# A change to a kernel

A Trainium2 kernel in raw Bass. Each change is traced through the code before it is run; then its result is given, and at the end why.

## The inputs

From the reference program:

~~~python
kernel_name = 'mk_xattn_ffn_d4_seqx_r8_f9d2dc'
~~~

The reference program's inputs, by name, type and shape:

~~~text
x: float32 [16, 128, 256]
ctx_2048: float32 [16, 128, 256]
fside_S2_0: float32 [128]
mask_SxS2_bc0: bool [128, 128]
mask_BxS2_bk0: bool [16, 128]
L0_xattn_Wq: float32 [256, 256]
L0_xattn_bq: float32 [256]
L0_xattn_Wk: float32 [64, 256]
L0_xattn_bk: float32 [64]
L0_xattn_Wv: float32 [64, 256]
L0_xattn_bv: float32 [64]
L0_xattn_Wo: float32 [256, 256]
L0_xattn_bo: float32 [256]
L0_ffn_w_gate: float32 [1024, 256]
L0_ffn_w_up: float32 [1024, 256]
L0_ffn_w_down: float32 [256, 1024]
L1_xattn_k: float32 [16, 256]
L1_ffn_w_norm: float32 [256]
L1_ffn_w_router: float32 [256, 32]
L1_ffn_w_gate: float32 [32, 256, 176]
L1_ffn_w_up: float32 [32, 256, 176]
L1_ffn_w_down: float32 [32, 176, 256]
L1_ffn_sw_gate: float32 [256, 704]
L1_ffn_sw_up: float32 [256, 704]
L1_ffn_sw_down: float32 [704, 256]
L1_ffn_w_shared_gate: float32 [256, 1]
L2_xattn_Wq: float32 [256, 256]
L2_xattn_Wk: float32 [64, 256]
L2_xattn_Wv: float32 [64, 256]
L2_xattn_Wfc: float32 [256, 256]
L2_xattn_bfc: float32 [256]
L2_ffn_Wr: float32 [16, 256]
L2_ffn_bias: float32 [16]
L2_ffn_Wg: float32 [16, 256, 128]
L2_ffn_Wu: float32 [16, 256, 128]
L2_ffn_Wd: float32 [16, 128, 256]
L2_ffn_sWg: float32 [256, 128]
L2_ffn_sWu: float32 [256, 128]
L2_ffn_sWd: float32 [128, 256]
L3_ffn_gate_kernel: float32 [256, 8]
L3_ffn_wi_0: float32 [8, 256, 256]
L3_ffn_wi_1: float32 [8, 256, 256]
L3_ffn_wo: float32 [8, 256, 256]
~~~

## The kernel

This version passes the check below. Parts that the changes do not touch are left out, as marked.

~~~python
from contextlib import ExitStack, contextmanager
import numpy as np
import concourse.bass as bass
from concourse import mybir
P = 128
B = 16
T = B * P
D = 256
KC = D // P
H, HD = 32, 8
G = 8
R = H // G
# ... lines 13 to 53 left out
def after(t, n):
    return not isinstance(t, int) or t >= n
def ahead(t, n, total=B):
    return not isinstance(t, int) or t + n < total
EPS_Q = float(np.float32(1e-5))
FF = 1024
# ... lines 60 to 64 left out
class Core:
    def __init__(self, nc, ctx, dram):
# ... lines 67 to 85 left out
        self.identb = self.sb("identb", [P, P], BF16)
        self.head_of_row = self.sb("head_of_row", [P, R])
# ... lines 88 to 91 left out
        self.ctxT = self.sb("ctxT_all", [P, KC, B, P], F32, self.early)
# ... lines 93 to 129 left out
def load_inputs(core):
    nc, dram = core.nc, core.dram
    with core.stage() as st:
        const = core.sem("load_const", st)
        x_in = [core.sem(f"x_in{n}", st) for n in range(B // X_PART)]
        band = core.sb("load_band", [P, 4, R], F32, st)
# ... lines 136 to 143 left out
        def _(pool):
            pool.memset(core.minus_half[:, :], -0.5).then_inc(const, 1)
            pool.memset(core.ident[:, :], 0.0).then_inc(const, 1)
            pool.memset(core.identb[:, :], 0.0).then_inc(const, 1)
            pool.wait_ge(const, 3)
            for m in (core.ident, core.identb):
# ... lines 150 to 153 left out
            pool.affine_select(out=band[:, :, :].rearrange("p g r -> p (g r)"), in_=band[:, :, :].rearrange("p g r -> p (g r)"), compare_op=ALU.is_ge, fill=0.0, base=0,
                               pattern=[[-HD, P // HD]], channel_multiplier=1).then_inc(const, 1)
            pool.wait_ge(const, 7)
            pool.affine_select(out=band[:, :, :].rearrange("p g r -> p (g r)"), in_=band[:, :, :].rearrange("p g r -> p (g r)"), compare_op=ALU.is_ge, fill=0.0, base=HD - 1,
                               pattern=[[HD, P // HD]], channel_multiplier=-1).then_inc(const, 1)
        @block.vector
        def _(dve):
# ... lines 161 to 164 left out
            dve.tensor_copy(core.same_block[:, :].rearrange("p (h i) -> p h i", i=HD),
                            band[:, :, :].rearrange("p g r -> p (g r)").unsqueeze(2).broadcast_to([P, P // HD, HD]))
            dve.drain()
            for rows, width in ((core.head_of_row, HD), (core.odd_head_of_row, 16)):
# ... lines 169 to 174 left out
def load_ahead(core, sp):
    for n, key in enumerate(("l0f_wg", "l0f_wu", "l0f_wd")):
        sp.dma_start(core.ffn_raw[n][:, :], core.dram[key]).then_inc(core.ffn_in[n], 16)
    sp.dma_start(core.had[:, :], core.dram["had"]).then_inc(core.had_in, 16)
    for c in range(KC):
        sp.dma_start(core.ctxT[:, c, :, :], core.dram["ctxT"][:, :, c, :].rearrange("b p t -> p b t"))\
# ... lines 181 to 183 left out
def hold_experts(core, name, ctx):
    E, FE = EXPERTS[name]
    FCH = min(FE, P)
    core.experts[name] = (core.sb(f"{name}_w_gu_all", [P, E * KC * 2 * FE], F32, ctx),
                          core.sb(f"{name}_w_d_all", [FCH, E * (FE // FCH) * D], F32, ctx))
def load_experts(core, sp, name):
    w_gu_all, w_d_all = core.experts[name]
    E = EXPERTS[name][0]
# ... lines 192 to 194 left out
def gqa_attention(core, name, w, masked):
    nc, dram = core.nc, core.dram
    with core.stage() as st:
# ... lines 198 to 201 left out
        wq, wk, wo = (sb(n, [P, KC, D]) for n in ("wq", "wk", "wo"))
        wv = sb("wv", [P, KC, G * HD])
        bias_o = sb("bias_o", [P, D])
        if masked:
            bias_q, bias_k = sb("bias_q", [P, KC]), sb("bias_k", [P, KC])
            bias_v = sb("bias_v", [P, G * HD])
            pad_u8, pair_u8 = sb("pad_u8", [P, T], U8), sb("pair_u8", [P, P], U8)
            pad_neg, pair_neg = sb("pad_neg", [P, T], BF16), sb("pair_neg", [P, P], BF16)
            mask = [sb(f"mask{u}", [P, P], BF16) for u in range(2)]
        ctxT = [sb(f"ctxT{u}", [P, KC, P]) for u in range(2)]
        xn = sb("xn", [P, D])
        xnT = sb("xnT", [P, KC, P])
        qT, kT = [sb(f"qT{u}", [P, KC, P]) for u in range(2)], sb("kT", [P, KC, P])
        k_head = [sb(f"k_head{u}", [P, KC, R, P]) for u in range(2)]
        v_aug = [sb(f"v_aug{u}", [P, G, 32]) for u in range(2)]
        neg_max = sb("neg_max", [P, 4, R])
        prob = [sb(f"prob{s}", [P, W4]) for s in range(8)]
        probT = [sb(f"probT{s}", [P, W4]) for s in range(8)]
        o_sb = [sb(f"o_sb{c}", [P, W4]) for c in range(2)]
        recip = sb("recip", [P, R, 4])
        attn = [sb(f"attn{u}", [P, D]) for u in range(2)]
        attnT = sb("attnT", [P, KC, P])
        y_sb = sb("y_sb", [P, D])
        ps_s = [core.ps(f"{name}_ps_s{s}", [P, W4], F32, st) for s in range(4)]
# ... lines 226 to 236 stand in the diff
        rstd_done = sem("rstd_done")
        block = st.enter_context(nc.Block())
        @block.sync
        def _(sp):
            def load_ctx(b, u):
                sp.dma_start(ctxT[u][:, :, :], dram["ctxT"][bass.ds(b, 1)].rearrange("a p c t -> p (a c) t"))\
                  .then_inc(ctx_in[u], 16)
            load_ctx(0, 0)
            for buf, key in ((wq, "wq"), (wk, "wk"), (wv, "wv"), (wo, "wo")):
                sp.dma_start(buf[:, :, :], dram[w[key]]).then_inc(w_in, 16)
            sp.dma_start(bias_o[:, :], dram[w["bo"]].partition_broadcast(P)).then_inc(w_in, 16)
            if masked:
                sp.dma_start(bias_q[:, :], dram[w["bq"]]).then_inc(w_in, 16)
                sp.dma_start(bias_k[:, :], dram[w["bk"]]).then_inc(w_in, 16)
                sp.dma_start(bias_v[:, :], dram[w["bv"]].partition_broadcast(P)).then_inc(w_in, 16)
                sp.dma_start(pair_u8[:, :], dram["pair_mask"]).then_inc(w_in, 16)
                sp.dma_start(pad_u8[:, :], dram["pad_mask"].partition_broadcast(P)).then_inc(w_in, 16)
            load_ctx(1, 1)
            if masked:
                load_ahead(core, sp)
            with sp.Fori(0, (B - 2) // 2) as i:
                for u in range(2):
                    sp.wait_ge(v_put, i * 2 + u + 1)
                    load_ctx(i * 2 + u + 2, u)
            if not masked:
                load_experts(core, sp, "l2f")
        @block.gpsimd
        def _(pool):
            all_rstd(pool, core, rstd_done)
            for u in range(2):
                pool.memset(v_aug[u][:, :, :], 0.0).then_inc(const_done, 1)
            pool.wait_ge(const_done, 2)
            for u in range(2):
                pool.memset(v_aug[u][:, :, HD], 1.0).then_inc(const_done, 1)
            if masked:
                pool.wait_ge(w_in, 16 * n_loads)
                pool.tensor_scalar(pair_neg[:, :], pair_u8[:, :], NEG, 1.0, ALU.mult, ALU.mult)
                pool.tensor_scalar(pad_neg[:, :], pad_u8[:, :], NEG, 1.0, ALU.mult, ALU.mult)
                pool.drain()
            def spread(b, u):
                if after(b, 2):
                    pool.wait_ge(s_put, b * G - G)
# ... lines 279 to 285 stand in the diff
                                       core.head_of_row[:, :].unsqueeze(2).broadcast_to([P, R, P]), ALU.mult)\
                        .then_inc(k_spread, 1)
            over_tiles(pool, spread)
        @block.vector
        def _(dve):
            def xn_of(b):
                if after(b, 1):
                    dve.wait_ge(xnT_put, b)
# ... lines 294 to 300 stand in the diff
                    dve.tensor_tensor(v_aug[u][:, :, 0:HD], psv, bias_v[:, :].rearrange("p (g d) -> p g d", g=G),
                                      ALU.add).then_inc(v_done, 1)
                else:
                    dve.tensor_copy(v_aug[u][:, :, 0:HD], psv).then_inc(v_done, 1)
            def find_max(b, c, j):
                n = b * G + 4 * c + j
                dve.wait_ge(s_put, n + 1)
                dve.tensor_reduce(neg_max[:, j, :], ps_s[j][:, :].rearrange("p (r k) -> p r k", r=R),
                                  AX.X, ALU.max, negate=True).then_inc(max_done, 1)
            def copy_probT(b, c, j):
                n = b * G + 4 * c + j
                dve.wait_ge(t_put, n + 1)
                if after(b, 1) and j == 0:
                    dve.wait_ge(pv_put, b * 2 + c - 1)
                dve.tensor_copy(probT[4 * c + j][:, :], ps_t[j % 2][:, :]).then_inc(t_done, 1)
            def weigh(b, u, c):
                dve.wait_ge(r_put, b * 2 + c + 1)
                o = ps_o[:, :].rearrange("p (r g e) -> p r g e", r=R, g=4)
                dve.reciprocal(recip[:, :, :], o[:, :, :, HD])
                dve.drain()
                if c == 0 and after(b, 2):
                    dve.wait_ge(a_put, b - 1)
                dve.tensor_tensor(attn[u][:, c * P:c * P + P].rearrange("p (g r d) -> p r g d", g=4, r=R),
                                  o[:, :, :, 0:HD], recip[:, :, :].unsqueeze(3).broadcast_to([P, R, 4, HD]),
                                  ALU.mult).then_inc(attn_done, 1)
            def add_to_x(b):
                dve.wait_ge(y_put, b + 1)
                dve.tensor_tensor(y_sb[:, :], ps_io[:, D:2 * D], bias_o[:, :], ALU.add).then_inc(y_read, 1)
                dve.drain()
# ... lines 330 to 365 stand in the diff
        def _(act):
# ... lines 367 to 389 stand in the diff
                if after(b, 1):
                    act.wait_ge(t_put, n - 7)
                for r in range(R):
                    last = act.activation(prob[4 * c + j][:, r * P:r * P + P], ps_s[j][:, r * P:r * P + P], ACT.Exp,
                                          bias=neg_max[:, j, r:r + 1])
                last.then_inc(exp_done, 1)
            def copy_o(b, c):
                act.wait_ge(pv_put, b * 2 + c + 1)
# ... lines 398 to 431 stand in the diff
                pe.wait_ge(xn_done, b + 1)
# ... lines 433 to 466 stand in the diff
                        pe.wait_ge(exp_done, b * G + 4 * c + j - 3)
                    pe.matmul(ps_s[j][:, :], qT[u][rows, c, :], k_head[u][rows, c, :, :].rearrange("p r k -> p (r k)"),
                              start=not masked, stop=True).then_inc(s_put, 1)
            def turn_prob(b, c, j):
                n = b * G + 4 * c + j
                pe.wait_ge(exp_done, n + 1)
                if c or j >= 2 or after(b, 1):
                    pe.wait_ge(t_done, n - 1)
                for r in range(R):
                    last = pe.transpose(ps_t[j % 2][:, r * P:r * P + P], prob[4 * c + j][:, r * P:r * P + P],
                                        core.ident[:, :])
                last.then_inc(t_put, 1)
            def weigh_values(b, c, u):
                pe.wait_ge(t_done, b * G + 4 * c + 4)
                if c == 0:
                    pe.wait_ge(v_done, b + 1)
                if c or after(b, 1):
                    pe.wait_ge(attn_done, b * 2 + c)
                for j in range(4):
                    last = pe.matmul(ps_o[32 * j:32 * j + 32, :], v_aug[u][:, 4 * c + j, :], probT[4 * c + j][:, :],
                                     start=True, stop=True)
                last.then_inc(pv_put, 1)
            def turn_o(b, c):
                pe.wait_ge(o_done, b * 2 + c + 1)
                for r in range(R):
                    last = pe.transpose(ps_o[:, r * P:r * P + P], o_sb[c][:, r * P:r * P + P], core.ident[:, :])
                last.then_inc(r_put, 1)
            def turn_attn(b, u):
# ... lines 495 to 502 stand in the diff
            def project_out(b):
                pe.wait_ge(a_done, b + 1)
                for c in range(KC):
# ... lines 506 to 545 stand in the diff
            project_out(B - 1)
def channel_attention(core, name):
    nc, dram = core.nc, core.dram
    CH, CD = 8, 16
    with core.stage() as st:
        def sb(n, shape, dt=F32):
            return core.sb(f"{name}_{n}", shape, dt, st)
        def sem(n):
            return core.sem(f"{name}_{n}", st)
        ctxT = [sb(f"ctxT{u}", [P, KC, P]) for u in range(2)]
        ctx = [sb(f"ctx{u}", [P, D]) for u in range(2)]
        xn = [sb(f"xn{u}", [P, D]) for u in range(2)]
        q_head = [sb(f"q_head{u}", [P, 2, D]) for u in range(2)]
        v_aug = [sb(f"v_aug{u}", [P, KC, CH, 32]) for u in range(2)]
        neg_max = sb("neg_max", [P, 4, 2])
# ... lines 561 to 565 left out
        ps_s = [core.ps(f"{name}_ps_s{s}", [P, W4], F32, st) for s in range(4)]
# ... lines 567 to 569 left out
        (const_done, xn_done, q_spread, v_done, s_put, max_done, exp_done, t_put, t_done_v, t_done_a, pv_put, o_done,
         r_put, attn_done, a_put, x_done) = (sem(n) for n in (
             "const_done", "xn_done", "q_spread", "v_done", "s_put", "max_done", "exp_done", "t_put",
             "t_done_v", "t_done_a", "pv_put", "o_done", "r_put", "attn_done", "a_put", "x_done"))
        ctx_in = [sem(f"ctx_in{u}") for u in range(2)]
        rstd_done = sem("rstd_done")
        block = st.enter_context(nc.Block())
        def ctx_loaded(eng, b, u):
            eng.wait_ge(ctx_in[u], (b - u) * 16 + 32)
        @block.sync
        def _(sp):
            def load_ctx(b, u):
                sp.dma_start(ctxT[u][:, :, :], dram["ctxT"][bass.ds(b, 1)].rearrange("a p c t -> p (a c) t"))\
                  .then_inc(ctx_in[u], 16)
                sp.dma_start(ctx[u][:, :], dram["ctx"][bass.ds(b, 1)].rearrange("a p d -> p (a d)"))\
                  .then_inc(ctx_in[u], 16)
            load_ctx(0, 0)
            load_ctx(1, 1)
            with sp.Fori(0, (B - 2) // 2) as i:
                for u in range(2):
                    sp.wait_ge(s_put, i * (2 * CH) + (u + 1) * CH)
                    sp.wait_ge(v_done, i * 2 + u + 1)
# ... lines 592 to 594 left out
        def _(pool):
            all_rstd(pool, core, rstd_done)
            for u in range(2):
                pool.memset(v_aug[u][:, :, :, :], 0.0).then_inc(const_done, 1)
            pool.wait_ge(const_done, 2)
            for u in range(2):
                pool.memset(v_aug[u][:, :, :, CD], 1.0).then_inc(const_done, 1)
            def spread(b, u):
                pool.wait_ge(xn_done, b + 1)
                if after(b, 2):
                    pool.wait_ge(s_put, b * CH - CH)
                pool.tensor_tensor(q_head[u][:, :, :], xn[u][:, :].unsqueeze(1).broadcast_to([P, 2, D]),
                                   core.odd_head_of_row[:, :].unsqueeze(2).broadcast_to([P, 2, D]), ALU.mult)\
# ... lines 608 to 610 left out
        def _(dve):
            def xn_of(b, u):
                if after(b, 2):
                    dve.wait_ge(q_spread, b - 1)
                normalise(dve, core, xn[u][:, :], b).then_inc(xn_done, 1)
            def find_max(b, c, j):
                dve.wait_ge(s_put, b * CH + 4 * c + j + 1)
                dve.tensor_reduce(neg_max[:, j, :], ps_s[j][:, :].rearrange("p (r k) -> p r k", r=2),
                                  AX.X, ALU.max, negate=True).then_inc(max_done, 1)
            def copy_probT(b, c, j):
                dve.wait_ge(t_put, b * CH + 4 * c + j + 1)
                if after(b, 1):
                    dve.wait_ge(pv_put, b * 2 + c - 1)
                dve.tensor_copy(probT[4 * c + j][:, :], ps_t[j % 2][:, :]).then_inc(t_done_v, 1)
            def weigh(b, u, c):
                dve.wait_ge(r_put, b * 2 + c + 1)
                o = ps_o[:, :].rearrange("p (m h e) -> p m h e", m=2, h=4)
                dve.reciprocal(recip[:, :, :], o[:, :, :, CD])
                dve.drain()
                if c == 0 and after(b, 2):
                    dve.wait_ge(a_put, b - 1)
                out = attn[u][:, :, :].rearrange("p m (h two d) -> p m h two d", two=2, d=CD)
                dve.tensor_tensor(out[:, :, :, c, :], o[:, :, :, 0:CD],
                                  recip[:, :, :].unsqueeze(3).broadcast_to([P, 2, 4, CD]), ALU.mult).then_inc(attn_done, 1)
            def add_to_x(b):
                dve.wait_ge(a_put, b + 1)
                dve.tensor_tensor(core.xt(b), core.xt(b), ps_out[:, :], ALU.add).then_inc(x_done, 1)
                dve.drain()
                row_stats(dve, core, b)
            def batch(b, u):
                for c in range(2):
                    if c == 0 and ahead(b, 1):
                        xn_of(b + 1, 1 - u)
                    find_max(b, c, 0)
                    find_max(b, c, 1)
                    before = (b, 0) if c else (b - 1, 1)
                    if c or after(b, 1):
                        copy_probT(*before, 1)
                    find_max(b, c, 2)
                    find_max(b, c, 3)
                    if c == 0 and after(b, 2):
                        add_to_x(b - 2)
                    if c or after(b, 1):
                        copy_probT(*before, 3)
                    if after(b, 1):
                        weigh(b - 1, 1 - u, c)
            dve.wait_ge(rstd_done, 1)
            xn_of(0, 0)
            over_tiles(dve, batch)
            copy_probT(B - 1, 1, 1)
            copy_probT(B - 1, 1, 3)
            weigh(B - 1, 1, 0)
            add_to_x(B - 2)
            weigh(B - 1, 1, 1)
            add_to_x(B - 1)
            finish_stats(dve, core)
        @block.scalar
        def _(act):
            def values(b, u):
                ctx_loaded(act, b, u)
                if after(b, 2):
                    act.wait_ge(pv_put, b * 2 - 2)
                act.activation(v_aug[u][:, :, :, 0:CD], ctxT[u][:, :, :].rearrange("p c (h d) -> p c h d", h=CH),
                               ACT.Copy).then_inc(v_done, 1)
            def exps(b, c, j):
                n = b * CH + 4 * c + j
                act.wait_ge(max_done, n + 1)
                if after(b, 1):
                    act.wait_ge(t_put, n - 7)
                for m in range(2):
                    last = act.activation(prob[4 * c + j][:, m * D:m * D + D], ps_s[j][:, m * D:m * D + D], ACT.Exp,
                                          bias=neg_max[:, j, m:m + 1])
                last.then_inc(exp_done, 1)
            def copy_probT(b, c, j):
                act.wait_ge(t_put, b * CH + 4 * c + j + 1)
                if after(b, 1):
                    act.wait_ge(pv_put, b * 2 + c - 1)
                act.activation(probT[4 * c + j][:, :], ps_t[j % 2][:, :], ACT.Copy).then_inc(t_done_a, 1)
            def copy_o(b, c):
                act.wait_ge(pv_put, b * 2 + c + 1)
                if after(b, 1):
                    act.wait_ge(r_put, b * 2 + c - 1)
                act.activation(o_sb[c][:, :], ps_o[:, :], ACT.Copy).then_inc(o_done, 1)
            def batch(b, u):
                for c in range(2):
                    before = (b, 0) if c else (b - 1, 1)
                    exps(b, c, 0)
                    if c or after(b, 1):
                        copy_probT(*before, 0)
                    exps(b, c, 1)
                    exps(b, c, 2)
                    if c or after(b, 1):
                        copy_probT(*before, 2)
                    exps(b, c, 3)
                    if after(b, 1):
                        copy_o(b - 1, c)
                    if c == 1 and ahead(b, 1):
                        values(b + 1, 1 - u)
            act.wait_ge(const_done, 4)
# ... lines 710 to 716 left out
        def _(pe):
            def scores(b, c, u):
                if c == 0:
                    ctx_loaded(pe, b, u)
                    pe.wait_ge(q_spread, b + 1)
                for m in range(2):
                    for j in range(4):
                        rows = slice(32 * j, 32 * j + 32)
                        if m == 0 and (c or after(b, 1)):
                            pe.wait_ge(exp_done, b * CH + 4 * c + j - 3)
                        mm = pe.matmul(ps_s[j][:, m * D:m * D + D], q_head[u][rows, c, m * P:m * P + P], ctx[u][rows, :],
                                       start=True, stop=True)
                        if m:
                            mm.then_inc(s_put, 1)
            def turn_prob(b, c, j):
                n = b * CH + 4 * c + j
                pe.wait_ge(exp_done, n + 1)
                if c or j >= 2 or after(b, 1):
                    pe.wait_ge((t_done_a, t_done_v)[j % 2], b * 4 + 2 * c + j // 2)
                for m in range(2):
                    for k in range(2):
                        last = pe.transpose(ps_t[j % 2][:, k * D + m * P:k * D + m * P + P],
                                            prob[4 * c + j][:, m * D + k * P:m * D + k * P + P], core.ident[:, :])
                last.then_inc(t_put, 1)
            def weigh_values(b, c, u):
                pe.wait_ge(t_done_a, b * 4 + 2 * c + 2)
                pe.wait_ge(t_done_v, b * 4 + 2 * c + 2)
                if c == 0:
                    pe.wait_ge(v_done, b + 1)
                if c or after(b, 1):
                    pe.wait_ge(attn_done, b * 2 + c)
                for k in range(2):
                    for j in range(4):
                        last = pe.matmul(ps_o[32 * j:32 * j + 32, :], v_aug[u][:, k, 2 * j + c, :],
                                         probT[4 * c + j][:, k * D:k * D + D], start=(k == 0), stop=(k == 1))
                last.then_inc(pv_put, 1)
            def turn_o(b, c):
                pe.wait_ge(o_done, b * 2 + c + 1)
                for m in range(2):
                    last = pe.transpose(ps_o[:, m * P:m * P + P], o_sb[c][:, m * P:m * P + P], core.ident[:, :])
                last.then_inc(r_put, 1)
            def turn_attn(b, u):
                pe.wait_ge(attn_done, b * 2 + 2)
                if after(b, 1):
                    pe.wait_ge(x_done, b)
                for m in range(2):
                    last = pe.transpose(ps_out[:, m * P:m * P + P], attn[u][:, m, :], core.ident[:, :])
                last.then_inc(a_put, 1)
            def batch(b, u):
                for c in range(2):
# ... lines 767 to 769 left out
                    before = (b, 0) if c else (b - 1, 1)
# ... lines 771 to 790 left out
def hadamard_ffn(core, name):
    nc, dram = core.nc, core.dram
    with core.stage() as st:
# ... lines 794 to 798 left out
        wq = [sb(f"w_int{n}", [P, KC * FF], BF16) for n in range(3)]
# ... lines 800 to 828 left out
        (const_done, sum_done, mean_put, scale_done, w_rounded, w_done, xq_done, deq_done, xqT_put, xqT_done, gate_put,
         up_put, silu_done, prod_done, mixed_done, mixT_put, mixT_done, had_put, b_scale, round_done, hq_done,
         hqT_put, hqT_done, y_put, x_done) = (sem(n) for n in (
# ... lines 832 to 837 left out
        def _(pool):
            all_rstd(pool, core, rstd_done)
            pool.memset(ones[:, :], 1.0).then_inc(const_done, 1)
            pool.memset(magic[:, :], MAGIC).then_inc(const_done, 1)
# ... lines 842 to 854 left out
        def _(dve):
# ... lines 856 to 864 left out
            def clip_weights():
                for n in range(3):
# ... lines 867 to 869 left out
                    dve.tensor_scalar(wq[n][:, :], raw[n][:, :], MAGIC, None, ALU.subtract).then_inc(w_done, 1)
# ... lines 871 to 909 left out
            def add_to_x(t, u):
                dve.wait_ge(y_put, t + 1)
                dve.scalar_tensor_tensor(out=core.xt(t), in0=ps_y, scalar=b_deq[u][:, :], in1=core.xt(t),
                                         op0=ALU.mult, op1=ALU.add).then_inc(x_done, 1)
                dve.drain()
                row_stats(dve, core, t)
# ... lines 916 to 936 left out
        def _(act):
            def copy_xqT(t, u):
# ... lines 939 to 941 left out
                act.activation(xqT[u][:, :, :].rearrange("p c t -> p (c t)"), ps_xqT, ACT.Copy).then_inc(xqT_done, 1)
# ... lines 943 to 948 left out
            def copy_mixedT(t, half):
# ... lines 950 to 952 left out
                act.activation(mixedT[:, half * W4:half * W4 + W4], ps_t[:, :], ACT.Copy).then_inc(mixT_done, 1)
# ... lines 954 to 959 left out
            def copy_hqT(t, half):
                act.wait_ge(hqT_put, 2 * t + half + 1)
                if after(t, 1) and half == 0:
                    act.wait_ge(y_put, t)
                act.activation(hqT[:, half * W4:half * W4 + W4], ps_hqT, ACT.Copy).then_inc(hqT_done, 1)
# ... lines 965 to 975 left out
            act.wait_ge(const_done, 2)
# ... lines 977 to 989 left out
        def _(pe):
# ... lines 991 to 1041 left out
            def down(t):
# ... lines 1043 to 1047 left out
                last.then_inc(y_put, 1)
# ... lines 1049 to 1061 left out
            pe.wait_ge(const_done, 2)
# ... lines 1063 to 1077 left out
def gated_long_conv(core, name):
# ... lines 1079 to 1081 left out
    with core.stage() as st:
# ... lines 1083 to 1086 left out
        ctxT, taps = core.ctxT, core.taps
# ... lines 1088 to 1093 left out
        ctx_in = [sem(f"ctx_in{r}") for r in range(RING)]
        rstd_done = sem("rstd_done")
        with ExitStack() as ph:
# ... lines 1097 to 1103 left out
            def _(sp):
                def load(b, r):
                    if after(b, RING):
                        sp.wait_ge(skipped, b - (RING - 1))
                    sp.dma_start(ctx[r][:, :], dram["ctx"][bass.ds(b, 1)].rearrange("a p d -> p (a d)"))\
                      .then_inc(ctx_in[r], 16)
# ... lines 1110 to 1114 left out
            def _(dve):
                dve.wait_ge(rstd_done, 1)
                dve.wait_ge(core.conv_in, 64)
                def gate(b, r):
                    u = r % 2
                    if after(b, 2):
                        dve.wait_ge(xnT_put, b - 1)
                    normalise(dve, core, xn[u][:, :], b).then_inc(xn_done, 1)
                    dve.drain()
                    dve.wait_ge(ctx_in[r], (b - r) * (16 // RING) + 16)
# ... lines 1125 to 1140 left out
            def _(act):
                def tile(b, u):
                    act.wait_ge(xnT_put, b + 1)
                    act.activation(vT[:, :, bass.ds(b, 1), :].rearrange("p c a t -> p c (a t)"),
                                   ps[u][:, 0:D].rearrange("p (c t) -> p c t", c=KC), ACT.Copy).then_inc(xnT_done, 1)
                over_tiles(act, tile)
            @block.tensor
            def _(pe):
                def tile(b, u):
                    pe.wait_ge(xn_done, b + 1)
# ... lines 1151 to 1241 left out
def moe_ffn(core, name, E, K, FE, capacity=None, shared=0, rms=False, biased=False, renorm=False, top_softmax=False,
# ... lines 1243 to 1250 left out
    with core.stage() as st:
# ... lines 1252 to 1266 left out
        before, onesb = sb("before", [P, P], BF16), sb("onesb", [P, P], BF16)
# ... lines 1268 to 1296 left out
        if biased:
            bias = sb("bias", [P, E])
# ... lines 1299 to 1888 left out
STAGES = {
# ... lines 1890 to 1895 left out
    "L0A": lambda core: gqa_attention(core, "l0a", dict(
        wq="l0a_wq", wk="l0a_wk", wv="l0a_wv", wo="l0a_wo", bq="l0a_bq", bk="l0a_bk", bv="l0a_bv", bo="l0a_bo"), True),
    "L2A": lambda core: gqa_attention(core, "l2a", dict(
        wq="l2a_wq", wk="l2a_wk", wv="l2a_wv", wo="l2a_wo", bo="l2a_bo"), False),
# ... lines 1900 to 1903 left out
        core = Core(nc, ctx, dram)
        core.out = out
# ... lines 1906 to 1980 left out
~~~

## The check

Each version is built for the chip and then run in the instruction-level simulator with its race detector on. The run must end, and the outputs must be finite and agree with the reference within bounds. A version can fail by a data race, a semaphore race, a deadlock, NaN or inf, wrong values, a read of memory that it has not written, or a refusal by the build. The simulator fills memory that was never written with NaN and refuses most reads of bytes that still belong to an earlier tile.

## Change 1, to the kernel above

~~~diff
--- before.py
+++ after.py
@@ -226,11 +226,11 @@
         ps_t = [core.ps(f"{name}_ps_t{s}", [P, W4], F32, st) for s in range(2)]
         ps_o = core.ps(f"{name}_ps_o", [P, W4], F32, st)
         ps_io = core.ps(f"{name}_ps_io", [P, W4], F32, st)
-        (w_in, const_done, mask_done, xn_done, xnT_put, xnT_done, qk_put, qk_done,
+        (w_in, const_done, mask_done, xn_done, xnT_put, xnT_done, q_put, q_done, k_put, k_done,
          k_spread, v_put, v_done, s_put, max_done, exp_done, t_put, t_done, pv_put, o_done, r_put, attn_done,
          a_put, a_done, y_put, y_read) = (sem(n) for n in (
-             "w_in", "const_done", "mask_done", "xn_done", "xnT_put", "xnT_done", "qk_put",
-             "qk_done", "k_spread", "v_put", "v_done", "s_put", "max_done", "exp_done", "t_put", "t_done",
+             "w_in", "const_done", "mask_done", "xn_done", "xnT_put", "xnT_done", "q_put", "q_done",
+             "k_put", "k_done", "k_spread", "v_put", "v_done", "s_put", "max_done", "exp_done", "t_put", "t_done",
              "pv_put", "o_done", "r_put", "attn_done", "a_put", "a_done", "y_put", "y_read"))
         ctx_in = [sem(f"ctx_in{u}") for u in range(2)]
         n_loads = 10 if masked else 5
@@ -279,7 +279,7 @@
                 if masked:
                     pool.tensor_tensor(mask[u][:, :], pair_neg[:, :], pad_neg[:, bass.ds(b * P, P)], ALU.add)\
                         .then_inc(mask_done, 1)
-                pool.wait_ge(qk_done, b * 4 + 4)
+                pool.wait_ge(k_done, b * 2 + 2)
                 for c in range(KC):
                     pool.tensor_tensor(k_head[u][:, c, :, :],
                                        kT[:, c:c + 1, :].broadcast_to([P, R, P]),
@@ -294,7 +294,7 @@
                 normalise(dve, core, xn[:, :], b).then_inc(xn_done, 1)
             def values(b, u):
                 dve.wait_ge(v_put, b + 1)
-                psv = ps_io[:, 0:G * HD].rearrange("p (g d) -> p g d", g=G)
+                psv = ps_io[:, D:D + G * HD].rearrange("p (g d) -> p g d", g=G)
                 if after(b, 2):
                     dve.wait_ge(pv_put, b * 2 - 2)
                 if masked:
@@ -330,36 +330,50 @@
                 dve.tensor_tensor(core.xt(b), core.xt(b), y_sb[:, :], ALU.add)
                 dve.drain()
                 row_stats(dve, core, b)
+            def copy_attnT(b):
+                dve.wait_ge(a_put, b + 1)
+                if after(b, 1):
+                    dve.wait_ge(y_put, b)
+                dve.tensor_copy(attnT[:, :, :].rearrange("p c t -> p (c t)"), ps_io[:, 0:D]).then_inc(a_done, 1)
             def batch(b, u):
-                for c in range(2):
-                    if c == 0 and ahead(b, 1):
-                        xn_of(b + 1)
-                    for j in range(4):
-                        find_max(b, c, j)
-                    before = (b, 0) if c else (b - 1, 1)
-                    if c or after(b, 1):
-                        copy_probT(*before, 0)
-                        copy_probT(*before, 1)
-                    if c == 0 and after(b, 2):
-                        add_to_x(b - 2)
-                    if c or after(b, 1):
-                        copy_probT(*before, 2)
-                        copy_probT(*before, 3)
-                    if c == 1 and ahead(b, 1):
-                        values(b + 1, 1 - u)
-                    if after(b, 1):
-                        weigh(b - 1, 1 - u, c)
+                if after(b, 2):
+                    weigh(b - 2, u, 1)
+                if ahead(b, 1):
+                    xn_of(b + 1)
+                for j in range(4):
+                    find_max(b, 0, j)
+                if after(b, 1):
+                    copy_probT(b - 1, 1, 0)
+                    copy_probT(b - 1, 1, 1)
+                if ahead(b, 1):
+                    values(b + 1, 1 - u)
+                if after(b, 2):
+                    copy_attnT(b - 2)
+                if after(b, 1):
+                    copy_probT(b - 1, 1, 2)
+                    copy_probT(b - 1, 1, 3)
+                if after(b, 2):
+                    add_to_x(b - 2)
+                if after(b, 1):
+                    weigh(b - 1, 1 - u, 0)
+                for j in range(4):
+                    find_max(b, 1, j)
+                for j in range(4):
+                    copy_probT(b, 0, j)
             dve.wait_ge(rstd_done, 1)
             xn_of(0)
             dve.wait_ge(w_in, 16 * n_loads)
             dve.wait_ge(const_done, 4)
             values(0, 0)
             over_tiles(dve, batch)
+            weigh(B - 2, 0, 1)
             for j in range(4):
                 copy_probT(B - 1, 1, j)
+            copy_attnT(B - 2)
+            add_to_x(B - 2)
             weigh(B - 1, 1, 0)
-            add_to_x(B - 2)
             weigh(B - 1, 1, 1)
+            copy_attnT(B - 1)
             add_to_x(B - 1)
             finish_stats(dve, core)
         @block.scalar
@@ -367,23 +381,29 @@
             def copy_xnT(b):
                 act.wait_ge(xnT_put, b + 1)
                 if after(b, 1):
-                    act.wait_ge(qk_put, b)
+                    act.wait_ge(q_put, b)
                 act.activation(xnT[:, :, :].rearrange("p c t -> p (c t)"), ps_io[:, 0:D], ACT.Copy)\
                     .then_inc(xnT_done, 1)
-            def copy_qk(b, u):
-                act.wait_ge(qk_put, b + 1)
+            def copy_k(b):
+                act.wait_ge(k_put, b + 1)
                 if after(b, 1):
                     act.wait_ge(k_spread, b * 2)
+                for c in range(KC):
+                    if masked:
+                        act.activation(kT[:, c, :], ps_io[:, c * P:c * P + P], ACT.Identity, bias=bias_k[:, c:c + 1])\
+                            .then_inc(k_done, 1)
+                    else:
+                        act.activation(kT[:, c, :], ps_io[:, c * P:c * P + P], ACT.Copy).then_inc(k_done, 1)
+            def copy_q(b, u):
+                act.wait_ge(q_put, b + 1)
                 if after(b, 2):
                     act.wait_ge(s_put, b * G - G)
-                for n, (to, bias) in enumerate(((kT, "k"), (qT[u], "q"))):
-                    for c in range(KC):
-                        src = ps_io[:, (KC - KC * n + c) * P:(KC - KC * n + c + 1) * P]
-                        if masked:
-                            act.activation(to[:, c, :], src, ACT.Identity,
-                                           bias=(bias_q if bias == "q" else bias_k)[:, c:c + 1]).then_inc(qk_done, 1)
-                        else:
-                            act.activation(to[:, c, :], src, ACT.Copy).then_inc(qk_done, 1)
+                for c in range(KC):
+                    src = ps_io[:, D + c * P:D + c * P + P]
+                    if masked:
+                        act.activation(qT[u][:, c, :], src, ACT.Identity, bias=bias_q[:, c:c + 1]).then_inc(q_done, 1)
+                    else:
+                        act.activation(qT[u][:, c, :], src, ACT.Copy).then_inc(q_done, 1)
             def exps(b, c, j):
                 n = b * G + 4 * c + j
                 act.wait_ge(max_done, n + 1)
@@ -398,34 +418,32 @@
                 if after(b, 1):
                     act.wait_ge(r_put, b * 2 + c - 1)
                 act.activation(o_sb[c][:, :], ps_o[:, :], ACT.Copy).then_inc(o_done, 1)
-            def copy_attnT(b):
-                act.wait_ge(a_put, b + 1)
+            def batch(b, u):
+                exps(b, 0, 0)
+                exps(b, 0, 1)
+                if ahead(b, 1):
+                    copy_k(b + 1)
+                exps(b, 0, 2)
+                exps(b, 0, 3)
                 if after(b, 1):
-                    act.wait_ge(y_put, b)
-                act.activation(attnT[:, :, :].rearrange("p c t -> p (c t)"), ps_io[:, 0:D], ACT.Copy)\
-                    .then_inc(a_done, 1)
-            def batch(b, u):
-                for c in range(2):
-                    exps(b, c, 0)
-                    exps(b, c, 1)
-                    if c == 1 and ahead(b, 1):
-                        copy_qk(b + 1, 1 - u)
-                    if c == 0 and after(b, 2):
-                        copy_attnT(b - 2)
-                    exps(b, c, 2)
-                    exps(b, c, 3)
-                    if after(b, 1):
-                        copy_o(b - 1, c)
-                    if c == 0 and ahead(b, 1):
-                        copy_xnT(b + 1)
+                    copy_o(b - 1, 0)
+                exps(b, 1, 0)
+                exps(b, 1, 1)
+                if ahead(b, 1):
+                    copy_xnT(b + 1)
+                exps(b, 1, 2)
+                exps(b, 1, 3)
+                if ahead(b, 1):
+                    copy_q(b + 1, 1 - u)
+                if after(b, 1):
+                    copy_o(b - 1, 1)
             copy_xnT(0)
             act.wait_ge(w_in, 16 * n_loads)
-            copy_qk(0, 0)
+            copy_q(0, 0)
+            copy_k(0)
             over_tiles(act, batch)
             copy_o(B - 1, 0)
-            copy_attnT(B - 2)
             copy_o(B - 1, 1)
-            copy_attnT(B - 1)
         @block.tensor
         def _(pe):
             def turn_xn(b):
@@ -433,34 +451,45 @@
                 if after(b, 3):
                     pe.wait_ge(y_read, b - 2)
                 elif b:
-                    pe.wait_ge(v_done, b)
+                    pe.wait_ge(v_done, b + 1)
                 for c in range(KC):
                     last = pe.transpose(ps_io[:, c * P:c * P + P], xn[:, c * P:c * P + P], core.ident[:, :])
                 last.then_inc(xnT_put, 1)
-            def project_qk(b, u):
+            def project_q(b):
                 pe.wait_ge(xnT_done, b + 1)
+                for m in range(KC):
+                    for c in range(KC):
+                        last = pe.matmul(ps_io[:, D + m * P:D + m * P + P], wq[:, c, m * P:m * P + P], xnT[:, c, :],
+                                         start=(c == 0), stop=(c == KC - 1))
+                last.then_inc(q_put, 1)
+            def project_k(b, u):
                 pe.wait_ge(ctx_in[u], (b - u) * 8 + 16)
-                for n, (wt, src) in enumerate(((wq, xnT), (wk, ctxT[u]))):
-                    for m in range(KC):
-                        for c in range(KC):
-                            last = pe.matmul(ps_io[:, (n * KC + m) * P:(n * KC + m + 1) * P],
-                                             wt[:, c, m * P:m * P + P], src[:, c, :], start=(c == 0), stop=(c == KC - 1))
-                last.then_inc(qk_put, 1)
+                pe.wait_ge(q_done, b * 2 if after(b, 1) else 2)
+                if after(b, 1) and not after(b, 2):
+                    pe.wait_ge(v_done, 1)
+                for m in range(KC):
+                    for c in range(KC):
+                        last = pe.matmul(ps_io[:, m * P:m * P + P], wk[:, c, m * P:m * P + P], ctxT[u][:, c, :],
+                                         start=(c == 0), stop=(c == KC - 1))
+                last.then_inc(k_put, 1)
             def project_v(b, u):
-                pe.wait_ge(qk_done, b * 4 + 4)
+                pe.wait_ge(k_done, b * 2 + 2)
                 for c in range(KC):
-                    last = pe.matmul(ps_io[:, 0:G * HD], ctxT[u][:, c, :], wv[:, c, :], start=(c == 0), stop=(c == KC - 1))
+                    last = pe.matmul(ps_io[:, D:D + G * HD], ctxT[u][:, c, :], wv[:, c, :], start=(c == 0), stop=(c == KC - 1))
                 last.then_inc(v_put, 1)
+            def masks(b, c, u):
+                if not masked:
+                    return
+                if c == 0:
+                    pe.wait_ge(mask_done, b + 1)
+                for j in range(4):
+                    if c or after(b, 1):
+                        pe.wait_ge(exp_done, b * G + 4 * c + j - 3)
+                    pe.matmul(ps_s[j][:, :].rearrange("p (r k) -> p r k", r=R), core.identb[:, :],
+                              mask[u][:, :].unsqueeze(1).broadcast_to([P, R, P]), start=True, stop=False)
             def scores(b, c, u):
-                if masked:
-                    if c == 0:
-                        pe.wait_ge(mask_done, b + 1)
-                    for j in range(4):
-                        if c or after(b, 1):
-                            pe.wait_ge(exp_done, b * G + 4 * c + j - 3)
-                        pe.matmul(ps_s[j][:, :].rearrange("p (r k) -> p r k", r=R), core.identb[:, :],
-                                  mask[u][:, :].unsqueeze(1).broadcast_to([P, R, P]), start=True, stop=False)
                 pe.wait_ge(k_spread, b * 2 + c + 1)
+                pe.wait_ge(q_done, b * 2 + c + 1)
                 for j in range(4):
                     rows = slice(32 * j, 32 * j + 32)
                     if not masked and (c or after(b, 1)):
@@ -495,8 +524,6 @@
                 pe.wait_ge(attn_done, b * 2 + 2)
                 if not ahead(b, 2):
                     pe.wait_ge(y_read, b)
-                else:
-                    pe.wait_ge(v_done, b + 3)
                 for c in range(KC):
                     last = pe.transpose(ps_io[:, c * P:c * P + P], attn[u][:, c * P:c * P + P], core.ident[:, :])
                 last.then_inc(a_put, 1)
@@ -506,40 +533,52 @@
                     last = pe.matmul(ps_io[:, D:2 * D], attnT[:, c, :], wo[:, c, :], start=(c == 0), stop=(c == KC - 1))
                 last.then_inc(y_put, 1)
             def batch(b, u):
-                for c in range(2):
-                    scores(b, c, u)
-                    if c == 0 and after(b, 2):
-                        turn_attn(b - 2, u)
-                    if c == 1 and ahead(b, 1):
-                        project_qk(b + 1, 1 - u)
-                    before = (b, 0) if c else (b - 1, 1)
-                    if c or after(b, 1):
-                        turn_prob(*before, 0)
-                        turn_prob(*before, 1)
-                    if after(b, 1):
-                        weigh_values(b - 1, c, 1 - u)
-                    if c == 0 and after(b, 2):
-                        project_out(b - 2)
-                    if c == 1 and ahead(b, 1):
-                        project_v(b + 1, 1 - u)
-                    if c or after(b, 1):
-                        turn_prob(*before, 2)
-                        turn_prob(*before, 3)
-                    if c == 0 and ahead(b, 1):
-                        turn_xn(b + 1)
-                    if after(b, 1):
-                        turn_o(b - 1, c)
+                masks(b, 0, u)
+                if after(b, 2):
+                    turn_o(b - 2, 1)
+                scores(b, 0, u)
+                if ahead(b, 1):
+                    project_k(b + 1, 1 - u)
+                if after(b, 1):
+                    turn_prob(b - 1, 1, 0)
+                    turn_prob(b - 1, 1, 1)
+                    weigh_values(b - 1, 0, 1 - u)
+                if ahead(b, 1):
+                    project_v(b + 1, 1 - u)
+                if after(b, 2):
+                    turn_attn(b - 2, u)
+                if after(b, 1):
+                    turn_prob(b - 1, 1, 2)
+                    turn_prob(b - 1, 1, 3)
+                if after(b, 2):
+                    project_out(b - 2)
+                masks(b, 1, u)
+                if after(b, 1):
+                    turn_o(b - 1, 0)
+                scores(b, 1, u)
+                if ahead(b, 1):
+                    turn_xn(b + 1)
+                turn_prob(b, 0, 0)
+                turn_prob(b, 0, 1)
+                if after(b, 1):
+                    weigh_values(b - 1, 1, 1 - u)
+                if ahead(b, 1):
+                    project_q(b + 1)
+                turn_prob(b, 0, 2)
+                turn_prob(b, 0, 3)
             turn_xn(0)
             pe.wait_ge(w_in, 16 * n_loads)
-            project_qk(0, 0)
+            project_q(0)
+            project_k(0, 0)
             project_v(0, 0)
             over_tiles(pe, batch)
+            turn_o(B - 2, 1)
             for j in range(4):
                 turn_prob(B - 1, 1, j)
             weigh_values(B - 1, 0, 1)
-            turn_o(B - 1, 0)
             turn_attn(B - 2, 0)
             project_out(B - 2)
+            turn_o(B - 1, 0)
             weigh_values(B - 1, 1, 1)
             turn_o(B - 1, 1)
             turn_attn(B - 1, 1)
~~~

### Trace

1. The hunks, in order.
 - `qk_put`/`qk_done` split into `q_put`, `q_done`, `k_put`, `k_done`.
 - Pool `spread` waits `k_done, b * 2 + 2`.
 - `values` reads `ps_io[:, D:D + G * HD]` instead of the left half.
 - DVE gains `copy_attnT`, and its `batch` is reordered: `weigh(b - 2, u, 1)` first, `values(b + 1)` after two `copy_probT` calls.
 - ACT gets `copy_k` and `copy_q`, loses `copy_attnT`, and its `batch` is reordered.
 - PE: `turn_xn` waits `v_done, b + 1` for small b. `project_q` writes the right half of `ps_io`, `project_k` the left, `project_v` the right. `masks` is split from `scores`.
 - `turn_attn` loses its `else` wait on `v_done`.
 - PE `batch` and epilogue are reordered.

2. Names and counts. `q_done` and `k_done` each rise by KC = 2 per tile; `q_put` and `k_put` by 1. Pool's `k_done >= 2b + 2` means both halves of tile b's kT. `scores` waits `q_done >= 2b + c + 1`, so chunk c of qT is written. All four names are made in the same `sem(n)` tuple, in matching order. No mismatch here.

3. Prologue. PE: `turn_xn(0)`, then `project_q(0)` after `xnT_done` 1, then `project_k(0, 0)` after `ctx_in[0]` 16 and `q_done` 2, then `project_v(0, 0)` after `k_done` 2. ACT runs `copy_xnT(0)`, `copy_q(0)`, `copy_k(0)` in that order, which matches PE. DVE then runs `values(0, 0)` at `v_put` 1. This moves.

4. Batch 0, by hand.
 - PE: `scores(0,0)` brings `s_put` to 4. `project_k(1)` waits `ctx_in[1]` 16, `q_done` 2 and `v_done` 1, all met.
 - ACT: `exps(0,0,0)`, `(0,0,1)`, then `copy_k(1)` at `k_put` 2 and `k_spread` 2; `k_done` becomes 4.
 - PE: `project_v(1)` brings `v_put` to 2. DVE's `values(1)` has b = 1, so no `pv_put` wait; `v_done` becomes 2.
 - PE: `masks(0,1)` needs `exp_done` 1 to 4, `scores(0,1)` follows, `turn_xn(1)` needs `v_done` 2, met. `turn_prob(0,0,2)` needs `t_done` 1, which comes from DVE after `find_max(0,1,*)`. `project_q(1)` needs `xnT_done` 2 from ACT after `exps(0,1,1)`.
 Batch 0 ends with `t_done` 4, `s_put` 8 and `pv_put` 0, because `weigh_values` first runs in batch 1.

5. Batch 1 on PE, up to the middle. `scores(1,0)` runs and `project_k(2)` waits `q_done` 4. `turn_prob(0,1,0)` has n = 4 and needs `t_done` 3. `turn_prob(0,1,1)` needs 4. `weigh_values(0, 0, 0)` needs `t_done` 4 and `v_done` 1 and brings `pv_put` to 1. `project_v(2)` brings `v_put` to 3. All of these can proceed.

6. Batch 1 on DVE. The order is `xn_of(2)`, `find_max(1,0,0..3)`, `copy_probT(0,1,0)`, `copy_probT(0,1,1)` (now `t_done` 6), `values(2, 0)`, `copy_probT(0,1,2)`, `copy_probT(0,1,3)`, `weigh(0,0,0)`. Can `values(2)` proceed? Its unchanged guard is `if after(b, 2): dve.wait_ge(pv_put, b * 2 - 2)`. With b = 2 this is `pv_put >= 2`. The guard is needed, since `v_aug[0]` still serves tile 0.

7. Who gives the second `pv_put`? The only increment is `last.then_inc(pv_put, 1)` in `weigh_values`, one per call. The first call was (0, 0); the second is `weigh_values(b - 1, 1, 1 - u)` in PE batch 1, that is tile 0 with c = 1, placed after `scores(b, 1, u)` and `turn_xn(b + 1)`. It opens with `pe.wait_ge(t_done, b * G + 4 * c + 4)` = 0 + 4 + 4 = 8. Values 7 and 8 of `t_done` come only from `copy_probT(0,1,2)` and `copy_probT(0,1,3)`. Both stand after `values(2, 0)` in the DVE stream.
 So DVE waits for `pv_put` 2, which PE gives only after `t_done` 8, which DVE gives only after that wait. The Trainium skill (VectorE notes on the PSUM page) states that the VectorE queue is strict FIFO, so the later copies cannot pass the blocked instruction.

8. Does another engine break the circle? No other line printed increments `t_done` or `pv_put` in `gqa_attention`. PE is held even earlier: `masks(1,1)` passes on `exp_done` 9 to 12, `turn_o(0,0)` passes on `o_done` 1, `scores(1,1)` passes, then `turn_xn(2)` asks `pe.wait_ge(v_done, b + 1)` = 3, which is `values(2)` itself. PE thus stops in front of `weigh_values(0, 1)` on the same DVE instruction. The old order avoided this: `values(b + 1)` came at c == 1, after all four copies of `(b - 1, 1)`, and PE issued `weigh_values(b - 1, 1)` before `project_v(b + 1)`.

9. Does the left-out `over_tiles` matter? `after` gives True for a symbolic tile as for 2, and `values(b + 1)` in any batch b >= 1 asks `pv_put >= 2b`, i.e. `weigh_values(b - 1, 1)`. The circle repeats for a middle trip: at b = 8 the wait is 16, supplied by `weigh_values(7, 1)`, which needs `t_done` 64, whose last copies follow `values(9)`. Peeling does not affect it.

10. Remaining place: `turn_attn(b - 2)` now follows `project_v(b + 1)` with only `attn_done, b * 2 + 2` of its own tile for b - 2, satisfied by `weigh(b - 2, u, 1)`, which DVE issues before `values(b + 1)`. A PE write of the left half could meet the DVE read of the right half in the same bank of `ps_io`; the Trainium skill's PSUM page calls such a bank-and-quadrant overlap a collision, whatever the columns. Its first instance is in batch 2, behind the blocked batch 1.
 The other `ps_io` handovers close: `project_k` on `q_done`, `project_v` on `k_done`, `project_out` on `a_done`, `turn_xn` on `y_read` or `v_done`, `project_q` on `xnT_done`.

11. Weighing. The circle in batch 1 (`values(2)` on `pv_put` 2, `weigh_values(0, 1)` on `t_done` 8) holds on every schedule and comes before the unguarded `turn_attn`. The run should be expected to stop in the first masked or unmasked `gqa_attention` stage, with DVE and PE waiting on each other.

Verdict before the run: it deadlocks (chance of passing: 2 in 100).

### Result

The version deadlocked.

~~~text
DeadlockException: Deadlock detected!
simulate(): machine quiescent with 15 timeline(s) still parked — deadlock:
  Core 0: PE waits for DVE, DVE waits for PE.
  The program has branches, so an instruction said to be still to come may never run.
  Core 0: PE is stuck at I-1423 (Matmult, kernel.py:456): l0a_v_done (Sem137) is 2 and must be >= 3. DVE I-325 (TensorTensor, kernel.py:301) would add 1, but DVE is stuck at it; 3 more instructions would add to it.
  Core 0: DVE is stuck at I-325 (TensorTensor, kernel.py:301): l0a_pv_put (Sem143) is 1 and must b
~~~

## Trying a fix

Steps 7 and 8 found it: PE's I-1423 is `turn_xn(2)`, with `l0a_v_done` 2 against 3; DVE's I-325 is `values(2)`, with `l0a_pv_put` 1, its bound cut off. A repair must issue `project_v` and `values` after `weigh_values(b - 1, 1)` and re-guard `ps_io`; no new buffer is needed.

~~~diff
--- before.py
+++ after.py
@@ -346,6 +346,4 @@
                     copy_probT(b - 1, 1, 0)
                     copy_probT(b - 1, 1, 1)
-                if ahead(b, 1):
-                    values(b + 1, 1 - u)
                 if after(b, 2):
                     copy_attnT(b - 2)
@@ -360,4 +358,6 @@
                     find_max(b, 1, j)
                 for j in range(4):
+                    if j == 2 and ahead(b, 1):
+                        values(b + 1, 1 - u)
                     copy_probT(b, 0, j)
             dve.wait_ge(rstd_done, 1)
@@ -452,5 +452,5 @@
                     pe.wait_ge(y_read, b - 2)
                 elif b:
-                    pe.wait_ge(v_done, b + 1)
+                    pe.wait_ge(k_done, b * 2 + 2)
                 for c in range(KC):
                     last = pe.transpose(ps_io[:, c * P:c * P + P], xn[:, c * P:c * P + P], core.ident[:, :])
@@ -458,4 +458,6 @@
             def project_q(b):
                 pe.wait_ge(xnT_done, b + 1)
+                if after(b, 1):
+                    pe.wait_ge(v_done, b + 1)
                 for m in range(KC):
                     for c in range(KC):
@@ -475,4 +477,5 @@
             def project_v(b, u):
                 pe.wait_ge(k_done, b * 2 + 2)
+                pe.wait_ge(xnT_done, b + 1)
                 for c in range(KC):
                     last = pe.matmul(ps_io[:, D:D + G * HD], ctxT[u][:, c, :], wv[:, c, :], start=(c == 0), stop=(c == KC - 1))
@@ -525,4 +528,6 @@
                 if not ahead(b, 2):
                     pe.wait_ge(y_read, b)
+                elif ahead(b, 3):
+                    pe.wait_ge(k_done, b * 2 + 8)
                 for c in range(KC):
                     last = pe.transpose(ps_io[:, c * P:c * P + P], attn[u][:, c * P:c * P + P], core.ident[:, :])
@@ -544,6 +549,4 @@
                     turn_prob(b - 1, 1, 1)
                     weigh_values(b - 1, 0, 1 - u)
-                if ahead(b, 1):
-                    project_v(b + 1, 1 - u)
                 if after(b, 2):
                     turn_attn(b - 2, u)
@@ -564,4 +567,5 @@
                     weigh_values(b - 1, 1, 1 - u)
                 if ahead(b, 1):
+                    project_v(b + 1, 1 - u)
                     project_q(b + 1)
                 turn_prob(b, 0, 2)
~~~

`values(b + 1)` now follows the copies that `weigh_values(b - 1, 1)` needs, so `pv_put` reaches 2b without it. `turn_attn` and the early `turn_xn` wait for `k_done`, `project_v` for `xnT_done`, `project_q` for `v_done`, so each reader of `ps_io` ends before PE writes again. The new waits could close another circle, but counting every batch and the epilogue finds none. The left-out `over_tiles` and a fault hidden behind the deadlock remain as risks. Chance of passing: 86 in 100.

The patched version passed the check.

The pass confirms that the circle is gone and finds no fault in the patched version, which was not run on a chip. It does not judge the unguarded `turn_attn` of step 10, because the patch changed that place too. The word "must" above was too strict: the guard on `pv_put` binds `values` alone, through the two `v_aug` buffers, and no run showed that `project_v` has to move. The patch cures. It gives up the early V projection: `project_v` and `values` move towards the end of the batch, and `project_q` waits for that read. No run tested alone the added `k_done`, `xnT_done` and `v_done` waits, so no run proves any of them needed.

## Why change 1 failed

The case is decided by a rule of the code: an instruction never starts if its semaphore count comes only from work that cannot run before it. Before the change, the place of `values` at `c == 1` behind all four copies protected the guard on `pv_put`.

A chip would be harmed: the PSUM page calls the VectorE queue strict FIFO and says MATMULs start in program order, so both engines would wait for ever.

The trace in hindsight. The verdict before the run was right. Steps 6 and 7 decided it, and step 8 named the very PE instruction that stood still. The result bears out `v_done` 2 of step 4 and `pv_put` 1 of step 5; it does not print the other counts. The circle in step 9 for a middle trip was not reached in the failing run.

Step 10's second fault, the unguarded `turn_attn` beside the read in `values`, was not reached either. In the patched version `values(b + 1)` comes after `turn_attn(b - 2)`, and `project_q` waits for its read. `turn_attn` now has `copy_k` as the reader to wait for, which `k_done, b * 2 + 8` does. The tile peeling in `over_tiles` is left out; step 9 showed that the circle does not depend on it.

To carry over. When a consumer step is moved earlier in one engine's loop body, find the instruction that supplies each of its wait counts and check that neither that supplier nor anything in front of it on its engine waits, directly or through other engines, for the moved step or for work now placed behind it.
